# A change to a kernel

A Trainium2 kernel in raw Bass. Each change is traced through the code before it is run; then its result is given, and at the end why.

## The inputs

From the reference program:

~~~python
kernel_name = 'mk_xattn_ffn_d2_seqx_r4_0a30f8'
~~~

The reference program's inputs, by name, type and shape:

~~~text
x: float32 [16, 112, 256]
ctx_1024: float32 [16, 375, 256]
mask_BxS_bk1: bool [16, 112]
L0_xattn_Wq: float32 [256, 1024]
L0_xattn_Wk: float32 [256, 1024]
L0_xattn_Wv: float32 [256, 1024]
L0_xattn_Wo: float32 [1024, 256]
L0_xattn_bo: float32 [256]
L0_ffn_gate_w: float32 [2, 256]
L0_ffn_w1: float32 [2, 256, 1024]
L0_ffn_b1: float32 [2, 1024]
L0_ffn_w2: float32 [2, 1024, 256]
L0_ffn_b2: float32 [2, 256]
L0_ffn_sw1: float32 [256, 1024]
L0_ffn_sb1: float32 [1024]
L0_ffn_sw2: float32 [1024, 256]
L0_ffn_sb2: float32 [256]
L1_ffn_weight_int8: int8 [256, 256]
L1_ffn_weight_scale: float32 [256, 1]
L1_ffn_bias: float32 [256]
~~~

## The kernel

This version passes the check below. Parts that the changes do not touch are left out, as marked.

~~~python
from contextlib import ExitStack
import concourse.bass as bass
from concourse import mybir
F32 = mybir.dt.float32
F32R = mybir.dt.float32r
BF16 = mybir.dt.bfloat16
I8 = mybir.dt.int8
U8 = mybir.dt.uint8
I32 = mybir.dt.int32
ALU = mybir.AluOpType
ACT = mybir.ActivationFunctionType
AX = mybir.AxisListType
P = 128
# ... lines 14 to 20 left out
def split_products(pairs):
    (a_hi, a_lo), (b_hi, b_lo) = pairs
    return ((a_hi, b_hi), (a_hi, b_lo), (a_lo, b_hi))
def positive(value):
    return value > 0 if isinstance(value, int) else True
def build_program(nc, x, ctx_t, ctx_n, row_mask, wq, wk, wv, wo, bo, gate, ffn_up, ffn_b1, ffn_down, ffn_b2,
                  w_int8, w_scale, q_bias, out):
    S, B, D = x.shape
    KT = D // P
    C = ctx_n.shape[1]
    CP = C + C % 2
    JT = 3
    CJ = C // JT
    INNER = wq.shape[2]
    DH = 64
    H = INNER // DH
    HH = H // 2
    PAIRS = HH // 2
    HID = ffn_up.shape[3]
    MT = HID // P
    SCALE = DH ** -0.5
    XSCALE = D ** -0.5
    assert JT * CJ == C and CJ <= P and S <= P and INNER == 2 * 512 and H * S <= 4 * 512
    GB = 4
    NG = B // GB
# ... lines 46 to 52 stand in the diff
        def sem(name):
            return ctx.enter_context(nc.semaphore(name))
        bank = [ctx.enter_context(nc.psum_tensor(f"bank{i}", [P, 512], F32)) for i in range(8)]
        bank_b = [bank[6 + i][:, :].bitcast(BF16) for i in range(2)]
        heads_bank = [bank[6], bank[7]]
        x_all = sb("x_all", [S, B, D])
        ident = sb("ident", [P, P])
        ident_b = sb("ident_b", [P, P], BF16)
        bo_row = sb("bo_row", [S, D])
        xn_t = sb("xn_t", [P, KT, B, S])
        class Norm:
            def __init__(self, name, n):
                self.stats = sb(f"{name}_stats", [S, n, 6])
                self.moments = sb(f"{name}_moments", [S, n, 2])
                self.var = sb(f"{name}_var", [S, n])
# ... lines 68 to 71 left out
                self.step = sem(f"{name}_step")
        norm1, norm2, norm3, norm4 = Norm("norm1", B), Norm("norm2", 1), Norm("norm3", GB), Norm("norm4", B)
        b1_col = sb("b1_col", [P, 3, MT])
        b2_part = sb("b2_part", [P, 3, KT])
        b2_col = sb("b2_col", [P, KT])
        gate_in = sb("gate_in", [P, KT, 2])
        gate_diff = sb("gate_diff", [P, KT])
        gate_rep = sb("gate_rep", [P, KT, P])
        mask_words = sb("mask_words", [S, B // 4], I32)
        mask_u8 = mask_words[:, :].bitcast(U8)
        mask_bias = sb("mask_bias", [S, B])
        neg_max = sb("neg_max", [S, 4])
        row_sum = sb("row_sum", [S, 4])
        row_rcp = sb("row_rcp", [S, 4])
        xn = [sb(f"xn{i}", [S, D])[:, :] for i in range(2)]
# ... lines 87 to 94 stand in the diff
            up_hi[e] = sb(f"up_hi{e}", [P, KT, HID], F32R, stack)
            up_lo[e] = sb(f"up_lo{e}", [P, KT, HID], F32R, stack)
            down_hi[e] = sb(f"down_hi{e}", [P, MT, D], F32R, stack)
            down_lo[e] = sb(f"down_lo{e}", [P, MT, D], F32R, stack)
        ffn_weights(SHARED, ctx)
        with ExitStack() as attn:
            wq_sb = sb("wq_sb", [P, KT, INNER], F32, attn)
            wk_hi, wk_lo = (sb(f"wk_{n}", [P, KT, INNER], F32R, attn) for n in ("hi", "lo"))
            wv_hi, wv_lo = (sb(f"wv_{n}", [P, KT, INNER], F32R, attn) for n in ("hi", "lo"))
            ctx_raw = sb("ctx_raw", [P, KT, CP], F32, attn)
            ctx_hi, ctx_lo = (sb(f"ctx_{n}", [P, KT, CP], F32R, attn) for n in ("hi", "lo"))
            k_stack, q_parts = [None, None], [None, None]
            k_stack[0] = sb("k_stack0", [P, HH, CP], F32R, attn)
            q_parts[0] = sb("q_parts0", [P, 2, 2, PAIRS, S], F32R, attn)
            wo_sb = sb("wo_sb", [P, H // 2, D], F32, attn)
            k_stack[1] = sb("k_stack1", [P, HH, CP], F32R, attn)
            q_parts[1] = sb("q_parts1", [P, 2, 2, PAIRS, S], F32R, attn)
# ... lines 112 to 118 stand in the diff
        ring_t = [r[:, JT * D:JT * D + KT * CP].rearrange("p (k c) -> p k c", k=KT) for r in ring]
        with ExitStack() as ffn:
            xs_hi, xs_lo = ([sb(f"xs_{n}{e}", [P, KT, GT], F32R, ffn) for e in range(3)] for n in ("hi", "lo"))
            not_one = sb("not_one", [P, GT], F32, ffn)
            hid = [sb(f"hid{i}", [P, GT], F32, ffn) for i in range(2)]
            hid_hi, hid_lo = ([sb(f"hid_{n}{i}", [P, GT], F32R, ffn) for i in range(3)] for n in ("hi", "lo"))
            y_t = sb("y_t", [P, KT, GT], F32, ffn)
            xn_more = sb("xn_more", [P, 2 * D], F32, ffn)
            xn += [xn_more[0:S, i * D:(i + 1) * D] for i in range(2)]
            ffn_weights(EXPERT0, ffn)
            ffn_weights(EXPERT1, ffn)
        spare = [r[:, JT * D + KT * CP:] for r in stage]
        energy = [r[0:S, 0:C] for r in spare]
        attn_p = energy
        y_flat = y_t[:, :, :].rearrange("p k n -> p (k n)")
        xq_t = [y_flat[:, i * KT * S:(i + 1) * KT * S].rearrange("p (k s) -> p k s", k=KT) for i in range(2)]
        attn_t = [r[0:CJ, 0:JT * S].rearrange("p (j s) -> p j s", j=JT) for r in (xn_more, y_flat[:, 2 * KT * S:])]
        x_biased = sb("x_biased", [S, B, D])
        ratio = [sb(f"ratio{i}", [S, GB * D]) for i in range(2)]
        xi = [sb(f"xi{i}", [S, GB, D], BF16) for i in range(2)]
        xi_t = [sb(f"xi_t{i}", [P, 2 * GB, S], BF16) for i in range(2)]
        wi = sb("wi", [P, KT, D], BF16)
        abs_row = sb("abs_row", [S, 1])
        abs_all = sb("abs_all", [S, 1])
        x_scale_rcp = sb("x_scale_rcp", [S, 1])
        x_scale = sb("x_scale", [S, 1])
        ratio_scale = sb("ratio_scale", [S, B])
        ratio_shift = sb("ratio_shift", [S, B])
        mean_rstd = sb("mean_rstd", [S, B])
        result = [r[0:S, 0:GB * D] for r in ring]
# ... lines 149 to 154 stand in the diff
        stage_loaded = [sem(f"stage_loaded{i}") for i in range(2)]
        weights_hi = sem("weights_hi")
        weights_split = sem("weights_split")
        ctx_loaded = sem("ctx_loaded")
        ctx_rounded = sem("ctx_rounded")
        ctx_split = sem("ctx_split")
        consts = sem("consts")
        pool_step = sem("pool_step")
        xn_ready = [sem(f"xn_ready{i}") for i in range(3)]
        xn_turned = [sem(f"xn_turned{i}") for i in range(3)]
        xn_t_ready = [sem(f"xn_t_ready{i}") for i in range(3)]
        q_doubled = sem("q_doubled")
        bo_added = sem("bo_added")
        proj_ready = [sem(f"proj_ready{i}") for i in range(2)]
        proj_used = [sem(f"proj_used{i}") for i in range(2)]
        hi_ready = sem("hi_ready")
        scores_ready = sem("scores_ready")
        max_ready = sem("max_ready")
        exp_ready = sem("exp_ready")
        rcp_ready = sem("rcp_ready")
        probs_ready = sem("probs_ready")
        turned_ready = sem("turned_ready")
# ... lines 177 to 182 stand in the diff
        gate_ready = sem("gate_ready")
        not_one_ready = sem("not_one_ready")
        xs_step = sem("xs_step")
        xs_ready = sem("xs_ready")
        up_ready = sem("up_ready")
        relu_ready = sem("relu_ready")
        hid_rounded = sem("hid_rounded")
        hid_ready = sem("hid_ready")
        down_ready = sem("down_ready")
        y_ready = sem("y_ready")
        y_turned = sem("y_turned")
        y_added = sem("y_added")
        ring_n_loaded = [sem(f"ring_n_loaded{i}") for i in range(4)]
        ring_t_loaded = [sem(f"ring_t_loaded{i}") for i in range(4)]
        energy_ready = sem("energy_ready")
# ... lines 198 to 226 left out
        WO_STEP = 4
# ... lines 228 to 240 left out
        def split_unit(first, project, u, c, s):
            if s == 0:
                return None if first and c == 0 else (u, HH - 1, c)
            return (u + 1, s - 1, 1 - c) if project else None
        def halves(b, last):
            return [(0, 2 * b, True, b), (1, 2 * b + 1, not last, b + 1)]
        PIECES = []
        for c in range(2):
            for src, hi, lo in ((wk, wk_hi, wk_lo), (wv, wv_hi, wv_lo)):
                half = slice(512 * c, 512 * c + 512)
                PIECES.append((src[:, :, half], hi[:, :, half], lo[:, :, half],
                               stage[len(PIECES) % 2][:, 1024 * c:1024 * c + 1024]
                               .rearrange("p (a b) -> p a b", a=KT)))
        FFN_PIECE = len(PIECES)
        for e in range(3):
            for src, hi, lo in ((ffn_up[e], up_hi[e], up_lo[e]), (ffn_down[e], down_hi[e], down_lo[e])):
# ... lines 257 to 263 stand in the diff
            def load_piece(i):
                src, _, _, place = PIECES[i]
                if i >= FFN_PIECE:
                    eng.wait_ge(weights_split, i - 1)
                eng.dma_start(place, src).then_inc(half_loaded[i] if i < FFN_PIECE else stage_loaded[i % 2], 16)
            def load_wq(c):
                half = slice(512 * c, 512 * c + 512)
                eng.dma_start(wq_sb[:, :, half], wq[:, :, half]).then_inc(wq_loaded[c], 16)
            eng.dma_start(x_all[:, 0:GB, :], x[:, 0:GB, :]).then_inc(x_loaded[0], 16)
            eng.wait_ge(consts, 1)
            eng.dma_start(ctx_raw[:, :, 0:C], ctx_t[0]).then_inc(ctx_loaded, 16)
            load_piece(0)
            load_wq(0)
            load_piece(1)
            load_piece(2)
            load_wq(1)
            eng.dma_start(bo_row[:, :], bo.rearrange("(a n) -> a n", a=1).broadcast_to([S, D])) \
               .then_inc(bo_loaded, 16)
            load_piece(3)
# ... lines 283 to 285 left out
            eng.dma_start(wo_sb[:, :, :], wo).then_inc(wo_loaded, 16)
# ... lines 287 to 289 left out
                    here, there = slice(DH * e, DH * e + DH), slice(DH - DH * e, 2 * DH - DH * e)
                    eng.dma_start(q_parts[c][there, e].bitcast(F32), q_parts[c][here, e].bitcast(F32)) \
                       .then_inc(q_doubled, 16)
            def batch(b):
                double_q(2 * b + 1, 1)
                double_q(2 * b + 2, 0)
                eng.wait_ge(ctx_split, b + 2)
                eng.dma_start(ctx_raw[:, :, 0:C], ctx_t[b + 2]).then_inc(ctx_loaded, 16)
            double_q(0, 0)
            load_piece(FFN_PIECE)
            load_piece(FFN_PIECE + 1)
            batch(0)
            eng.dma_start(b1_col[:, :, :], ffn_b1).then_inc(small_loaded, 16)
            eng.dma_start(b2_part[:, :, :], ffn_b2).then_inc(small_loaded, 16)
            eng.dma_start(gate_in[:, :, :], gate).then_inc(small_loaded, 16)
# ... lines 305 to 323 stand in the diff
                eng.dma_start(ring_t[r][:, :, 0:C], ctx_t[b]).then_inc(ring_t_loaded[r], 16)
            eng.wait_ge(weights_split, len(PIECES))
            for r in range(4):
                load_ring_t(r, r)
                load_ring_n(r, r)
            with eng.Fori(1, B // 4) as q:
                for r in range(4):
                    eng.wait_ge(energy_ready, 4 * q + r - 3)
                    load_ring_t(4 * q + r, r)
                    eng.wait_ge(mix_ready, 4 * q + r - 3)
                    load_ring_n(4 * q + r, r)
            for i in range(NG):
                for j in range(2):
                    if (i, j) in VECTOR_SUMS:
                        eng.wait_ge(vector_result_ready, VECTOR_SUMS.index((i, j)) + 1)
# ... lines 339 to 341 left out
                    eng.dma_start(out[:, b:b + 2, :], result[i][:, 2 * D * j:2 * D * j + 2 * D]
# ... lines 343 to 345 left out
        def _(eng):
# ... lines 347 to 357 left out
            def batch(b, last=False):
                for c, u, project, _ in halves(b, last):
                    for s in range(HH):
                        g, r = HH * u + s, s % 4
# ... lines 362 to 364 left out
                        eng.tensor_tensor(probs[r][:, :], probs[r][:, :], row_rcp[:, r:r + 1].broadcast_to([S, C]),
# ... lines 366 to 385 left out
            for i in range(NG):
                for j in range(2):
# ... lines 388 to 391 left out
                    half = result[i][:, 2 * D * j:2 * D * j + 2 * D]
# ... lines 393 to 395 left out
        def _(eng):
            def piece_hi(i):
                _, hi, _, place = PIECES[i]
                if i < FFN_PIECE:
                    eng.wait_ge(half_loaded[i], 16)
                else:
                    eng.wait_ge(stage_loaded[i % 2], 16 * ((i - FFN_PIECE) // 2 + 1))
                eng.activation(hi, place, ACT.Copy).then_inc(weights_hi, 1)
            def tokens_out(which, b, psum):
                eng.wait_ge(xn_turned[which], b + 1)
                eng.activation(xn_t[:, :, b, :], psum[:, 0:KT * S].rearrange("p (k s) -> p k s", k=KT), ACT.Copy) \
                   .then_inc(xn_t_ready[which], 1)
            def unit(f, k, cf):
                eng.wait_ge(proj_ready[k % 2], unit_count(f, k))
                if k == Q_UNIT:
                    ps = bank[0][:, 0:PAIRS * S].rearrange("p (a s) -> p a s", a=PAIRS)
                    for e in range(2):
                        rows = slice(DH * e, DH * e + DH)
                        q = eng.activation(q_parts[cf][rows, e, 0], ps[rows], ACT.Copy, scale=SCALE)
                    q.then_inc(hi_ready, 1)
                elif k < V_UNIT:
                    for e in range(2):
                        rows = slice(DH * e, DH * e + DH)
                        o = eng.activation(k_stack[cf][rows, 2 * (k - K_UNIT) + e, :], bank[k % 2][rows, 0:CP],
                                           ACT.Copy)
                    o.then_inc(hi_ready, 1)
                else:
                    eng.activation(v_sb[cf][:, k - V_UNIT, :], bank[k % 2][0:CJ, :], ACT.Copy) \
# ... lines 424 to 430 stand in the diff
                eng.wait_ge(turned_ready, g + 1)
                eng.activation(probs_t[1][:, :, :], bank[5][0:CJ, 0:JT * S].rearrange("p (j s) -> p j s", j=JT),
                               ACT.Copy).then_inc(probs_t_ready[1], 1)
            def batch(b, first=False, last=False):
                for c, u, project, _ in halves(b, last):
                    for s in range(HH):
                        g = HH * u + s
                        r = (HH * c + s) % 4
                        leaving = split_unit(first, project, u, c, s)
                        if leaving:
                            unit(*leaving)
                        if s == NORM_STEP + 1 and c == 0 and not last:
                            tokens_out(0, b + 1, heads_bank[1])
                        if s == NORM_STEP + 1 and c == 1 and not first:
                            tokens_out(1, b - 1, heads_bank[0])
                        if s == 3 and not (first and c == 0):
                            heads_out(u - 1, 1 - c)
                        eng.wait_ge(max_ready, g + 1)
                        eng.activation(probs[r][:, :], bank[2 + s % 2][0:S, 0:C], ACT.Exp,
                                       bias=neg_max[:, r:r + 1], accum_out=row_sum[:, r:r + 1]) \
                           .then_inc(exp_ready, 1)
                        if s % 2 == 1 and not (first and c == 0 and s < 2):
# ... lines 453 to 458 stand in the diff
            tokens_out(0, 0, heads_bank[0])
            piece_hi(1)
            for k in range(4):
                unit(0, k, 0)
            piece_hi(2)
            unit(0, 4, 0)
            piece_hi(3)
            for k in range(V_UNIT, 8):
                unit(0, k, 0)
            batch(0, first=True)
            with eng.Fori(1, B - 1) as b:
                batch(b)
            batch(B - 1, last=True)
            probs_out(B * H - 1)
            heads_out(2 * B - 1, 1)
            def group_out(g):
                for i in range(2):
                    eng.wait_ge(xn_turned[2], 2 * g + i + 1)
                    for j in range(2):
                        o = eng.activation(xn_t[:, :, GB * g + 2 * i + j, :],
                                           bank[6 + i][:, j * KT * S:(j + 1) * KT * S]
                                           .rearrange("p (k s) -> p k s", k=KT), ACT.Copy)
                    o.then_inc(xn_t_ready[2], 1)
            def query(t, j):
                eng.activation(xq_t[j % 2], xn_t[:, :, t, :], ACT.Copy, scale=XSCALE).then_inc(query_ready, 1)
# ... lines 484 to 494 left out
            def attn_out(t, j, tail=False):
                eng.wait_ge(p2_turned, t + 1)
                eng.activation(attn_t[j % 2], attention_banks(j, tail)[1][0:CJ, 0:JT * S]
                               .rearrange("p (j s) -> p j s", j=JT), ACT.Copy).then_inc(p2_t_ready, 1)
            def relus(g, first=False):
                t0 = GB * (g - 1)
                for n in range(STAGES):
# ... lines 502 to 516 left out
                    if first and n in SPLIT_STAGES:
                        piece_hi(EXPERT_PIECE + SPLIT_STAGES.index(n))
                    if first and n == TOKENS_STAGE:
                        tokens_out(1, B - 1, heads_bank[0])
# ... lines 521 to 549 left out
            def ratios(i):
                if i >= 2:
                    eng.wait_ge(clip_ready, i - 1)
                for j in range(GB // 2 if i == 0 else 0, GB):
                    b = GB * i + j
                    o = eng.activation(ratio[i % 2][:, j * D:(j + 1) * D], x_all[:, b, :], ACT.Identity,
                                       scale=ratio_scale[:, b:b + 1], bias=ratio_shift[:, b:b + 1])
                o.then_inc(ratio_ready, 1)
            def xi_out(i):
# ... lines 559 to 561 left out
                eng.activation(xi_t[i % 2][:, :, :], bank_b[i % 2][:, 0:2 * GB * S]
                               .rearrange("p (a s) -> p a s", a=2 * GB), ACT.Copy).then_inc(xi_t_ready, 1)
# ... lines 564 to 570 left out
        def _(eng):
            def piece_lo(i):
                _, hi, lo, place = PIECES[i]
                eng.wait_ge(weights_hi, i + 1)
                eng.tensor_tensor(lo, place, hi.bitcast(F32), ALU.subtract).then_inc(weights_split, 1)
            def split_ctx(b):
                if not (isinstance(b, int) and b == 0):
# ... lines 578 to 580 left out
                eng.tensor_tensor(ctx_lo[:, :, :], ctx_raw[:, :, :], ctx_hi[:, :, :].bitcast(F32), ALU.subtract) \
# ... lines 582 to 615 left out
            def normalise(which, norm, b, j, dest):
                return eng.tensor_scalar(dest, x_all[:, b, :], norm.moments[:, j, 0:1],
                                         norm.rstd[:, bass.ds(j, 1)], ALU.subtract, ALU.mult) \
# ... lines 619 to 624 left out
            def unit_lo(f, k, cf):
                eng.wait_ge(hi_ready, hi_count(f, k))
                if k == Q_UNIT:
                    ps = bank[0][:, 0:PAIRS * S].rearrange("p (a s) -> p a s", a=PAIRS)
                    for e in range(2):
                        rows = slice(DH * e, DH * e + DH)
                        q = eng.scalar_tensor_tensor(out=q_parts[cf][rows, e, 1], in0=ps[rows], scalar=SCALE,
                                                     in1=q_parts[cf][rows, e, 0].bitcast(F32),
                                                     op0=ALU.mult, op1=ALU.subtract)
                    q.then_inc(proj_used[0], 1)
                else:
                    for e in range(2):
                        here, there = slice(DH * e, DH * e + DH), slice(DH - DH * e, 2 * DH - DH * e)
                        h = 2 * (k - K_UNIT) + e
                        o = eng.tensor_tensor(k_stack[cf][there, h, :], bank[k % 2][here, 0:CP],
                                              k_stack[cf][here, h, :].bitcast(F32), ALU.subtract)
                    o.then_inc(proj_used[k % 2], 1)
            def rcp(g, r):
                eng.wait_ge(exp_ready, g + 1)
                eng.reciprocal(row_rcp[:, r:r + 1], row_sum[:, r:r + 1]).then_inc(rcp_ready, 1)
            def probs_out(g):
# ... lines 646 to 651 stand in the diff
                   .then_inc(x_added, 1)
            def split_shared(g):
                src = xn_t[:, :, bass.ds(GB * g, GB), :].rearrange("p k b s -> p k (b s)")
                eng.tensor_copy(xs_hi[SHARED][:, :, :], src).then_inc(xs_step, 1)
                eng.wait_ge(xs_step, 3 * g + 1)
                eng.tensor_tensor(xs_lo[SHARED][:, :, :], src, xs_hi[SHARED][:, :, :].bitcast(F32), ALU.subtract) \
                   .then_inc(xs_ready, 1)
            def choose_experts(g):
                eng.wait_ge(gate_ready, g + 1)
                eng.tensor_scalar(not_one[:, :], (bank[1] if isinstance(g, int) and g == 0 else bank[5])[:, 0:GT], 0.0, None, ALU.is_le).then_inc(not_one_ready, 1)
            def batch(b, first=False, last=False):
                for c, u, project, bf in halves(b, last):
                    for s in range(HH):
                        g = HH * u + s
                        n = HH * c + s
# ... lines 667 to 670 left out
                        eng.wait_ge(scores_ready, g + 1)
                        eng.tensor_reduce(neg_max[:, n % 4:n % 4 + 1], bank[2 + s % 2][0:S, 0:C], AX.X, ALU.max,
                                          negate=True).then_inc(max_ready, 1)
                        leaving = split_unit(first, project, u, c, s)
                        if leaving and leaving[1] < V_UNIT:
                            unit_lo(*leaving)
                        if project and c == 1 and s == 0:
                            eng.wait_ge(proj_ready[1], unit_count(u, 7))
                            split_ctx(b + 1)
                        if s == WO_STEP + 1 and not (first and c == 0):
                            eng.wait_ge(bo_added, b if c == 0 else b + 1)
                            x_update(b - 1 if c == 0 else b, u - 1, 1 - c)
                        if s == WO_STEP and c == 0 and not last:
                            normalise(0, norm1, b + 1, b + 1, xn[0])
                        if first:
# ... lines 686 to 693 stand in the diff
                            split_shared(0)
                        if last and c == 1 and s == 4:
                            choose_experts(0)
                        if s % 2 == 0 and not (first and n < 2):
                            probs_out(g - 2)
            def norm2_waits(b, c, s):
                if (c, s) == (0, WO_STEP + 2):
                    eng.wait_ge(x_added, 2 * b + 2)
                if (c, s) == (0, WO_STEP + 3):
                    eng.wait_ge(norm2.step, (2 + NORM_OPS) * b + 1)
            def norm2_steps(b, c, s):
                base = (2 + NORM_OPS) * b
                if (c, s) == (0, WO_STEP + 2):
                    norm_stats(norm2, 0, b)
                if (c, s) == (0, WO_STEP + 3):
# ... lines 709 to 735 left out
                unit_lo(0, k, 0)
            piece_lo(2)
            norm_batches(norm1, 2 + NORM_OPS, 1, GB - 1)
            batch(0, first=True)
            with eng.Fori(1, B - 1) as b:
                batch(b)
            eng.wait_ge(small_loaded, 16 * SMALL_LOADS)
            eng.tensor_tensor(gate_diff[:, :], gate_in[:, :, 1], gate_in[:, :, 0], ALU.subtract).then_inc(gate_step, 1)
            eng.tensor_tensor(b2_col[:, :], b2_part[:, 0, :], b2_part[:, 1, :], ALU.add).then_inc(gate_step, 1)
            eng.wait_ge(gate_step, 2)
            eng.tensor_tensor(b2_col[:, :], b2_col[:, :], b2_part[:, 2, :], ALU.add).then_inc(gate_step, 1)
            eng.tensor_copy(gate_rep[:, :, :], gate_diff[:, :].rearrange("p (k a) -> p k a", a=1)
                            .broadcast_to([P, KT, P])).then_inc(gate_step, 1)
            eng.tensor_scalar(mask_bias[:, :], mask_u8, 1.0, NEG_BIG, ALU.subtract, ALU.mult).then_inc(mask_ready, 1)
            batch(B - 1, last=True)
# ... lines 751 to 756 stand in the diff
                    x_update(B - 1, 2 * B - 1, 1)
                    eng.wait_ge(x_added, 2 * B)
                    norm_stats(norm2, 0, B - 1)
                    eng.wait_ge(norm2.step, base + 1)
                    norm_moments(norm2, 0)
                if NORM2_STAGE <= n < NORM2_STAGE + 3:
                    i = 5 * (n - NORM2_STAGE)
                    for i in range(i, min(i + 5, NORM_OPS)):
                        norm_op(norm2, base + 2, i, slice(0, 1))
                if n == NORM2_STAGE + 3:
                    eng.wait_ge(norm2.step, base + 2 + NORM_OPS)
                    normalise(1, norm2, B - 1, 0, xn[1])
            def mask_expert0(g):
                eng.wait_ge(not_one_ready, g + 1)
                eng.wait_ge(xs_ready, 3 * g + 1)
# ... lines 772 to 776 left out
            def mask_expert1(g):
                eng.wait_ge(xs_ready, 3 * g + 2)
                for part in (xs_hi, xs_lo):
                    o = eng.tensor_tensor(part[EXPERT1][:, :, :], part[SHARED][:, :, :].bitcast(F32),
                                          part[EXPERT0][:, :, :].bitcast(F32), ALU.subtract)
# ... lines 782 to 789 left out
            def update(t, j, tail=False):
                eng.wait_ge(mix_ready, t + 1)
                eng.wait_ge(rcp2_ready, t + 1)
                eng.scalar_tensor_tensor(out=x_all[:, t, :], in0=attention_banks(j, tail)[2][0:S, 0:D],
# ... lines 794 to 802 left out
            def hidden(g, first=False, last=False):
                t0 = GB * (g - 1)
                for n in range(STAGES):
                    if not first:
                        norm3_waits(g - 1, n)
                        for j in attending(n, 1):
                            largest(t0 + j, j)
                        for j in attending(n, 2):
                            rcp2(t0 + j, j)
                        for j in attending(n, 4):
                            update(t0 + j, j)
                    eng.wait_ge(relu_ready, STAGES * g + n + 1)
                    eng.tensor_copy(hid_hi[n % 3][:, :], hid[n % 2][:, :]).then_inc(hid_rounded, 1)
                    eng.wait_ge(hid_rounded, STAGES * g + n + 1)
                    eng.tensor_tensor(hid_lo[n % 3][:, :], hid[n % 2][:, :], hid_hi[n % 3][:, :].bitcast(F32),
                                      ALU.subtract).then_inc(hid_ready, 1)
                    if first:
# ... lines 820 to 826 stand in the diff
                    if not first:
                        if n == UPDATE_STAGE:
                            y_update(g - 1)
                        norm3_steps(g - 1, n)
                        for j in attending(n, 4):
                            eng.wait_ge(x2_added, t0 + j + 1)
                            last_stats(t0 + j)
                    if n == GATE_STAGE + 1 and not last:
                        choose_experts(g + 1)
                    if n == MT + 2 and not last:
                        split_shared(g + 1)
                    if n == 2 * MT + 2 and not last:
                        mask_expert0(g + 1)
                if first:
                    eng.wait_ge(xn_t_ready[1], B)
                if not last:
# ... lines 843 to 901 left out
            for i in range(NORM_OPS):
# ... lines 903 to 905 left out
                if i == 10:
                    eng.wait_ge(extreme_step, 2 * B)
                    for e in range(2):
                        eng.tensor_tensor(extreme[:, e, :], extreme[:, e, :], norm4.moments[:, :, 0],
                                          ALU.subtract).then_inc(extreme_step, 1)
# ... lines 911 to 928 left out
                   .then_inc(scale_step, 1)
            def ratio_of(b):
                return eng.tensor_scalar(ratio[0][:, b * D:(b + 1) * D], x_all[:, b, :], norm4.moments[:, b, 0:1],
                                         ratio_scale[:, b:b + 1], ALU.subtract, ALU.mult)
            eng.wait_ge(scale_step, 6)
            for b in range(GB // 2):
                ratio_of(b).then_inc(clipped, 1)
            def quantise(i):
                eng.wait_ge(ratio_ready, i + 1)
                eng.wait_ge(clipped, GB // 2 + i)
                eng.tensor_scalar(ratio[i % 2][:, :], ratio[i % 2][:, :], QMAX, -QMAX - 1.0, ALU.min, ALU.max) \
                   .then_inc(clipped, 1)
                eng.wait_ge(clipped, GB // 2 + i + 1)
                if i >= 2:
                    eng.wait_ge(xi_turned, i - 1)
# ... lines 944 to 954 stand in the diff
                        eng.wait_ge(scaled_ready, 2 * i + j + 1)
                        eng.wait_ge(bias_added, 2 * i + j + 1)
                        half = result[i][:, 2 * D * j:2 * D * j + 2 * D]
                        eng.tensor_tensor(half, half, x_biased[:, GB * i + 2 * j:GB * i + 2 * j + 2, :]
                                          .rearrange("s a d -> s (a d)"), ALU.add).then_inc(vector_result_ready, 1)
            for i in range(NG):
                quantise(i)
                if i >= 2:
                    rescale(i - 2)
            rescale(NG - 2)
            rescale(NG - 1)
        @block.tensor
        def _(eng):
            def turn_tokens(which, b, psum):
                eng.wait_ge(xn_ready[which], b + 1)
# ... lines 970 to 972 left out
            def unit(f, k, cf, bf):
                if positive(unit_count(f, k) - 1):
                    eng.wait_ge(proj_used[k % 2], unit_count(f, k) - 1)
                if k == Q_UNIT:
                    if cf == 0:
                        eng.wait_ge(xn_t_ready[0], bf + 1)
                    for p in range(PAIRS):
                        for kt in range(KT):
                            col = (PAIRS * cf + p) * P
                            m = eng.matmul(bank[0][:, p * S:(p + 1) * S], wq_sb[:, kt, col:col + P],
                                           xn_t[:, kt, bf, :], start=(kt == 0), stop=(kt == KT - 1))
                else:
# ... lines 985 to 987 left out
                    for kt in range(KT):
                        if k < V_UNIT:
                            col = (PAIRS * cf + k - K_UNIT) * P
# ... lines 991 to 998 left out
                        for wp, ap in split_products((w, a)):
                            m = eng.matmul(dest, wp, ap, start=(n == 0), stop=(n == 3 * KT - 1))
# ... lines 1001 to 1018 left out
                t.then_inc(turned_ready, 1)
            def mix_values(g, u, c, s, tokens_turned=None):
                if s == 0:
                    for k in range(V_UNIT, 8):
                        eng.wait_ge(proj_used[k % 2], unit_count(u, k))
                    if positive(u - 1):
                        eng.wait_ge(x_added, u - 1)
                    if c == 0 and positive(u - 2):
                        eng.wait_ge(xn_t_ready[1], tokens_turned)
                    if c == 1:
                        eng.wait_ge(xn_t_ready[0], tokens_turned)
                eng.wait_ge(probs_t_ready[s % 2], HH // 2 * u + s // 2 + 1)
                rows = slice(DH * (s % 2), DH * (s % 2) + DH)
                for j in range(JT):
                    m = eng.matmul(heads_bank[c][rows, (s // 2) * S:(s // 2 + 1) * S],
                                   v_sb[c][:, j, s * DH:(s + 1) * DH], probs_t[s % 2][:, j, :],
# ... lines 1035 to 1046 stand in the diff
                    m = eng.matmul((bank[1] if isinstance(g, int) and g == 0 else bank[5])[:, 0:GT], gate_rep[:, k, :],
                                   xn_t[:, k, bass.ds(GB * g, GB), :].rearrange("p b s -> p (b s)"),
                                   start=(k == 0), stop=(k == KT - 1))
                m.then_inc(gate_ready, 1)
            def batch(b, first=False, last=False):
                for c, u, project, bf in halves(b, last):
                    for s in range(HH):
                        g, n = HH * u + s, HH * c + s
                        scores(g, u, c, s)
                        if last and c == 1 and s == 2:
                            eng.wait_ge(gate_step, 4)
                            eng.wait_ge(proj_used[1], unit_count(u, 7))
                            gate_difference(0)
                        if project:
                            if first and c == 0 and s == 0:
                                eng.wait_ge(wq_loaded[1], 16)
                            if first and c == 0 and s == K_UNIT:
                                eng.wait_ge(weights_split, 3)
                            if first and c == 0 and s == V_UNIT:
                                eng.wait_ge(weights_split, 4)
                            unit(u + 1, s, 1 - c, bf)
                        if s == WO_STEP and not (first and c == 0):
# ... lines 1069 to 1071 left out
                        if s == NORM_STEP and c == 0 and not last:
                            turn_tokens(0, b + 1, heads_bank[1])
                        if s == NORM_STEP and c == 1 and not first:
                            turn_tokens(1, b - 1, heads_bank[0])
                        if not (first and n < 2):
                            turn_probs(g - 2, (n - 2) % 4)
                        if not (first and n < 3):
                            back = s < 3
                            turned = (B if last else b + 2) if c == 1 else b - 1
                            mix_values(g - 3, u - 1 if back else u, (1 - c) if back else c, (s - 3) % HH, turned)
            eng.wait_ge(consts, 3)
            turn_tokens(0, 0, heads_bank[0])
            eng.wait_ge(wq_loaded[0], 16)
            unit(0, 0, 0, 0)
            eng.wait_ge(weights_split, 1)
            for k in range(K_UNIT, V_UNIT):
                unit(0, k, 0, 0)
            eng.wait_ge(weights_split, 2)
# ... lines 1090 to 1095 left out
            G = B * H
# ... lines 1097 to 1101 left out
            def turn_y(g):
                if positive(g):
                    eng.wait_ge(x2_added, GB * g)
                for i in range(2):
                    eng.wait_ge(y_ready, KT * g + KT)
                    for j in range(2):
                        for k in range(KT):
                            t = eng.transpose(bank[6 + i][0:S, j * D + k * P:j * D + (k + 1) * P],
                                              y_t[:, k, (2 * i + j) * S:(2 * i + j + 1) * S], ident[:, :])
                    t.then_inc(y_turned, 1)
            def down(g, n):
# ... lines 1113 to 1116 left out
                if isinstance(g, int) and g == 0 and m == 0 and e > 0:
                    eng.wait_ge(weights_split, FFN_PIECE + 2 + 2 * e)
                for k in range(KT):
                    w = [t[e][:, m, k * P:(k + 1) * P] for t in (down_hi, down_lo)]
                    for i, (wp, ap) in enumerate(split_products((w, (hid_hi[n % 3][:, :], hid_lo[n % 3][:, :])))):
                        mm = eng.matmul(bank[3 + k][:, 0:GT], wp, ap, start=(n == 0 and i == 0),
# ... lines 1123 to 1153 left out
            def mix_context(g, j, tail=False):
# ... lines 1155 to 1160 left out
                for i in range(JT):
                    m = eng.matmul(attention_banks(j, tail)[2][0:S, 0:D], attn_t[j % 2][:, i, :],
                                   ring_n[j][:, i, :], start=(i == 0), stop=(i == JT - 1))
                m.then_inc(mix_ready, 1)
            def feed_forward(g, first=False, last=False):
                for n in range(STAGES):
                    e, m = divmod(n, MT)
                    if m == 0:
                        eng.wait_ge(xs_ready, 3 * g + e + 1)
                        if isinstance(g, int) and g == 0:
                            eng.wait_ge(weights_split, FFN_PIECE + 1 + 2 * e)
# ... lines 1172 to 1174 left out
                    for k in range(KT):
                        w = [t[e][:, k, m * P:(m + 1) * P] for t in (up_hi, up_lo)]
                        for wp, ap in split_products((w, (xs_hi[e][:, k, :], xs_lo[e][:, k, :]))):
                            mm = eng.matmul(bank[n % 3][:, 0:GT], wp, ap, start=(i == 0), stop=(i == 3 * KT - 1))
# ... lines 1179 to 1183 left out
                    if first and n == TOKENS_STAGE:
                        turn_tokens(1, B - 1, heads_bank[0])
# ... lines 1186 to 1228 left out
            def products(i):
# ... lines 1230 to 1232 left out
                for h in range(2):
                    if i >= 2:
                        eng.wait_ge(scaled_ready, 2 * (i - 2) + h + 1)
                    for j in range(2):
                        for k in range(KT):
                            m = eng.matmul(bank[2 * (i % 2) + h][0:S, j * D:(j + 1) * D],
# ... lines 1239 to 1246 left out
def kernel(**inputs):
# ... lines 1248 to 1258 left out
    laid = {
# ... lines 1260 to 1276 left out
        "w_scale": np.asarray(inputs["L1_ffn_weight_scale"])[:, 0],
# ... lines 1278 to 1290 left out
~~~

## The check

Each version is built for the chip and then run in the instruction-level simulator with its race detector on. The run must end, and the outputs must be finite and agree with the reference within bounds. A version can fail by a data race, a semaphore race, a deadlock, NaN or inf, wrong values, a read of memory that it has not written, or a refusal by the build. The simulator fills memory that was never written with NaN and refuses most reads of bytes that still belong to an earlier tile.

## Change 1, to the kernel above

~~~diff
--- before.py
+++ after.py
@@ -46,7 +46,7 @@
     GT = GB * S
     STAGES = 3 * MT
     SHARED, EXPERT0, EXPERT1 = 0, 1, 2
-    SMALL_LOADS = 9
+    SMALL_LOADS = 7
     with ExitStack() as ctx:
         def sb(name, shape, dt=F32, stack=ctx):
             return stack.enter_context(nc.sbuf_tensor(name, shape, dt))
@@ -87,8 +87,12 @@
         extreme = sb("extreme", [S, 2, B])
         wi_words = sb("wi_words", [P, KT, D // 4], I32)
         wi_raw = wi_words[:, :, :].rearrange("p k n -> p (k n)").bitcast(I8)
-        ws_row = sb("ws_row", [S, 2, D])
+        with ExitStack() as shared:
+            heads_lo = sb("heads_lo", [P, PAIRS, S], F32R, shared)
+        ws_row = sb("ws_row", [S, 2 * D])[:, :]
         qb_row = sb("qb_row", [S, 2, D])
+        with ExitStack() as shared:
+            wo_hi, wo_lo = (sb(f"wo_{n}", [P, H // 2, D], F32R, shared) for n in ("hi", "lo"))
         stage = [sb(f"stage{i}", [P, 2048]) for i in range(2)]
         up_hi, up_lo, down_hi, down_lo = {}, {}, {}, {}
         def ffn_weights(e, stack):
@@ -112,7 +116,9 @@
             v_sb = [sb(f"v{c}", [CJ, JT, 512], F32, attn) for c in range(2)]
             probs = [sb(f"probs{i}", [S, C], F32, attn) for i in range(4)]
             probs_t = [sb(f"probs_t{i}", [CJ, JT, S], F32, attn) for i in range(2)]
-            heads_t = sb("heads_t", [P, PAIRS, S], F32, attn)
+            with ExitStack() as shared:
+                heads_t = sb("heads_t", [P, PAIRS, S], F32, shared)
+            heads_hi = sb("heads_hi", [P, PAIRS, S], F32R, attn)
         ring_more = [sb(f"ring_more{i}", [P, JT * D + KT * CP]) for i in range(2)]
         ring = [stage[0][:, :], stage[1][:, :], ring_more[0][:, :], ring_more[1][:, :]]
         ring_n = [r[0:CJ, 0:JT * D].rearrange("p (j d) -> p j d", j=JT) for r in ring]
@@ -149,6 +155,7 @@
         x_loaded = [sem(f"x_loaded{i}") for i in range(2)]
         small_loaded = sem("small_loaded")
         bo_loaded = sem("bo_loaded")
+        ws_loaded = sem("ws_loaded")
         wq_loaded = [sem(f"wq_loaded{c}") for c in range(2)]
         wo_loaded = sem("wo_loaded")
         half_loaded = [sem(f"half_loaded{i}") for i in range(4)]
@@ -177,6 +184,9 @@
         probs_t_ready = [sem(f"probs_t_ready{i}") for i in range(2)]
         heads_ready = sem("heads_ready")
         heads_t_ready = sem("heads_t_ready")
+        heads_split = sem("heads_split")
+        wo_rounded = sem("wo_rounded")
+        wo_split = sem("wo_split")
         wo_ready = sem("wo_ready")
         x_added = sem("x_added")
         gate_step = sem("gate_step")
@@ -257,7 +267,7 @@
                 PIECES.append((src, hi[:, :, :], lo[:, :, :], stage[len(PIECES) % 2][:, :]
                                .rearrange("p (a b) -> p a b", a=src.shape[1])))
         EXPERT_PIECE = FFN_PIECE + 2
-        SPLIT_STAGES = (0, 4, 8, 12)
+        SPLIT_STAGES = (4, 6, 10, 12)
         VECTOR_SUMS = [(2, 1), (3, 1)]
         @block.sync
         def _(eng):
@@ -305,19 +315,19 @@
             eng.dma_start(mask_words[:, :], row_mask).then_inc(small_loaded, 16)
             eng.dma_start(wi_words[:, :, :], w_int8).then_inc(small_loaded, 16)
             for j in range(2):
-                eng.dma_start(ws_row[:, j, :], w_scale.rearrange("(a n) -> a n", a=1).broadcast_to([S, D])) \
-                   .then_inc(small_loaded, 16)
                 eng.dma_start(qb_row[:, j, :], q_bias.rearrange("(a n) -> a n", a=1).broadcast_to([S, D])) \
                    .then_inc(small_loaded, 16)
-            for i in range(EXPERT_PIECE, EXPERT_PIECE + 2):
-                load_piece(i)
             with eng.Fori(1, B - 2) as b:
                 batch(b)
             double_q(2 * B - 3, 1)
             double_q(2 * B - 2, 0)
             double_q(2 * B - 1, 1)
-            for i in range(EXPERT_PIECE + 2, len(PIECES)):
+            eng.wait_ge(wo_ready, 2 * B)
+            for i in range(EXPERT_PIECE, len(PIECES)):
                 load_piece(i)
+            for j in range(2):
+                eng.dma_start(ws_row[:, j * D:(j + 1) * D],
+                              w_scale.rearrange("(a n) -> a n", a=1).broadcast_to([S, D])).then_inc(ws_loaded, 16)
             def load_ring_n(b, r):
                 eng.dma_start(ring_n[r], ctx_n[b].rearrange("(j p) d -> p j d", j=JT)).then_inc(ring_n_loaded[r], 16)
             def load_ring_t(b, r):
@@ -424,7 +434,7 @@
                        .then_inc(proj_used[k % 2], 1)
             def heads_out(u, c):
                 eng.wait_ge(heads_ready, HH * (u + 1))
-                eng.activation(heads_t[:, :, :],
+                eng.activation((heads_t if isinstance(u, int) and u == 0 else heads_hi)[:, :, :],
                                heads_bank[c][:, 0:PAIRS * S].rearrange("p (a s) -> p a s", a=PAIRS), ACT.Copy) \
                    .then_inc(heads_t_ready, 1)
             def probs_out(g):
@@ -453,6 +463,10 @@
                             probs_out(g - 2)
                         if first and s == WO_STEP:
                             piece_hi(FFN_PIECE + c)
+                        if first and c == 1 and s == WO_STEP + 2:
+                            eng.wait_ge(weights_split, FFN_PIECE + 2)
+                            eng.wait_ge(wo_loaded, 16)
+                            eng.activation(wo_hi[:, :, :], wo_sb[:, :, :], ACT.Copy).then_inc(wo_rounded, 1)
             eng.wait_ge(ctx_loaded, 16)
             eng.activation(ctx_hi[:, :, :], ctx_raw[:, :, :], ACT.Copy).then_inc(ctx_rounded, 1)
             piece_hi(0)
@@ -646,6 +660,11 @@
                 eng.wait_ge(turned_ready, g + 1)
                 eng.tensor_copy(probs_t[0][:, :, :], bank[4][0:CJ, 0:JT * S].rearrange("p (j s) -> p j s", j=JT)) \
                    .then_inc(probs_t_ready[0], 1)
+            def heads_rest(u, c):
+                eng.wait_ge(heads_t_ready, u + 1)
+                eng.tensor_tensor(heads_lo[:, :, :],
+                                  heads_bank[c][:, 0:PAIRS * S].rearrange("p (a s) -> p a s", a=PAIRS),
+                                  heads_hi[:, :, :].bitcast(F32), ALU.subtract).then_inc(heads_split, 1)
             def x_update(b, u, c):
                 eng.wait_ge(wo_ready, u + 1)
                 eng.tensor_tensor(x_all[:, b, :], x_all[:, b, :], heads_bank[c][0:S, 0:D], ALU.add) \
@@ -686,8 +705,14 @@
                             norm1_steps(n)
                             if n == 3:
                                 piece_lo(3)
+                        if s == 3 and not (first and n <= HH):
+                            heads_rest(u - 1, 1 - c)
                         if first and s == WO_STEP + 1:
                             piece_lo(FFN_PIECE + c)
+                        if first and c == 1 and s == WO_STEP + 3:
+                            eng.wait_ge(wo_rounded, 1)
+                            eng.tensor_tensor(wo_lo[:, :, :], wo_sb[:, :, :], wo_hi[:, :, :].bitcast(F32), ALU.subtract) \
+                               .then_inc(wo_split, 1)
                         if not first:
                             norm2_steps(b - 1, c, s)
                         if last and c == 1 and s == 2:
@@ -751,6 +776,7 @@
             G = B * H
             rcp(G - 1, 3)
             probs_out(G - 2)
+            heads_rest(2 * B - 1, 1)
             def finish_attention(n):
                 base = (2 + NORM_OPS) * (B - 1)
                 if n == SUM_STAGE:
@@ -820,7 +846,7 @@
                         finish_attention(n)
                     if first and n == 3:
                         mask_expert0(0)
-                    if first and n == 7:
+                    if first and n == 9:
                         mask_expert1(0)
                     if first and n - 1 in SPLIT_STAGES:
                         piece_lo(EXPERT_PIECE + SPLIT_STAGES.index(n - 1))
@@ -944,11 +970,13 @@
                 eng.tensor_scalar(xi[i % 2][:, :, :].rearrange("s g d -> s (g d)"), ratio[i % 2][:, :],
                                   ROUND_MAGIC, ROUND_MAGIC, ALU.add, ALU.subtract).then_inc(clip_ready, 1)
             def rescale(i):
+                if i == 0:
+                    eng.wait_ge(ws_loaded, 32)
                 for j in range(2):
                     eng.wait_ge(acc_ready, 2 * i + j + 1)
                     eng.scalar_tensor_tensor(out=result[i][:, 2 * D * j:2 * D * j + 2 * D],
                                              in0=bank[2 * (i % 2) + j][0:S, :], scalar=x_scale[:, 0:1],
-                                             in1=ws_row[:, :, :].rearrange("s a d -> s (a d)"),
+                                             in1=ws_row,
                                              op0=ALU.mult, op1=ALU.mult).then_inc(scaled_ready, 1)
                 for j in range(2):
                     if (i, j) in VECTOR_SUMS:
@@ -1035,12 +1063,23 @@
                                    start=(j == 0), stop=(j == JT - 1))
                 m.then_inc(heads_ready, 1)
             def project_out(u, c):
-                eng.wait_ge(heads_t_ready, u + 1)
+                out_bank = heads_bank[c][0:S, 0:D]
                 if isinstance(u, int) and u == 0:
+                    eng.wait_ge(heads_t_ready, 1)
                     eng.wait_ge(wo_loaded, 16)
-                for p in range(PAIRS):
-                    m = eng.matmul(heads_bank[c][0:S, 0:D], heads_t[:, p, :], wo_sb[:, PAIRS * c + p, :],
-                                   start=(p == 0), stop=(p == PAIRS - 1))
+                    for p in range(PAIRS):
+                        m = eng.matmul(out_bank, heads_t[:, p, :], wo_sb[:, PAIRS * c + p, :],
+                                       start=(p == 0), stop=(p == PAIRS - 1))
+                else:
+                    eng.wait_ge(heads_split, u)
+                    eng.wait_ge(wo_split, 1)
+                    n = 0
+                    for p in range(PAIRS):
+                        w = [t[:, p, :] for t in (heads_hi, heads_lo)]
+                        a = [t[:, PAIRS * c + p, :] for t in (wo_hi, wo_lo)]
+                        for wp, ap in split_products((w, a)):
+                            m = eng.matmul(out_bank, wp, ap, start=(n == 0), stop=(n == 3 * PAIRS - 1))
+                            n += 1
                 m.then_inc(wo_ready, 1)
             def gate_difference(g):
                 for k in range(KT):
~~~

### Trace

1. Hunks in order.
- `SMALL_LOADS` 9 to 7, the count behind the wait on `small_loaded`.
- `heads_lo` (F32R) is allocated in a stack that closes at once. `ws_row` [S, 2D] follows and reuses those bytes.
- `wo_hi` and `wo_lo` (F32R) are allocated in a stack that closes at once. `stage` follows and reuses those bytes.
- `heads_t` is allocated in a closed stack. `heads_hi` follows with the same shape and takes the same bytes.
- New semaphores: `ws_loaded`, `heads_split`, `wo_rounded`, `wo_split`.
- `SPLIT_STAGES` becomes (4, 6, 10, 12).
- Sync: the `ws_row` loads and all four expert pieces move behind `wait_ge(wo_ready, 2 * B)`.
- Scalar: `heads_out` writes `heads_t` for u = 0, otherwise `heads_hi`. A new copy fills `wo_hi`.
- Vector: new `heads_rest`, a new write of `wo_lo`, a final `heads_rest(2 * B - 1, 1)`, `mask_expert1(0)` moves from n = 7 to n = 9, and `rescale` waits on `ws_loaded`.
- Tensor: `project_out` uses split products for u ≥ 1.

2. Sizes. INNER = 1024 and DH = 64 give H = 16, HH = 8, PAIRS = 4. A stage slice of 1024 columns holds KT × 512, so KT = 2 and D = 256. An FFN piece fills 2048 columns, so HID = 1024, MT = 8, STAGES = 24. `wo_hi` and `wo_lo` are 8 × 256 × 4 = 8 KiB each, the size of `stage[0]` and `stage[1]`: `wo_hi` lies over `stage[0]` and `wo_lo` over `stage[1]`. `heads_lo` is 16·S bytes, at most 2048, and `ws_row` is 2048 bytes. All three overlays reuse bytes, so SBUF use does not grow.

3. `small_loaded`. The printed loads are `b1_col`, `b2_part`, `gate_in`, `mask_words`, `wi_words` and two of `qb_row`: seven, so the wait for 112 is the full count. `ws_loaded` gets two increments of 16 and is waited on at 32, also the full count.

4. First writes of the overlays on `stage`. FFN_PIECE = 4. Piece 4 uses `stage[0]`, piece 5 `stage[1]`. `piece_lo(4)` runs at c = 0, s = 5 and `piece_lo(5)` at c = 1, s = 5, bringing `weights_split` to 6. Does `wo_hi` overwrite a piece still being read? The scalar engine waits `weights_split ≥ FFN_PIECE + 2` = 6 at c = 1, s = 6, which covers every earlier reader of both stages. `wo_lo` is written behind `wo_rounded ≥ 1`, which follows that wait. `wo_sb` is read behind `wo_loaded`, directly on scalar and through `wo_rounded` on vector.

5. When is `wo_split` first needed? `project_out(u - 1, ...)` belongs to s = WO_STEP; its call lies in lines left out. u = 0 is projected at first batch, c = 1, s = 4, on the plain path. u = 1 is projected in the loop at b = 1, c = 0, s = 4, after vector raised `wo_split` at c = 1, s = 7 of the first batch. No cycle arises there.

6. Count of `heads_split`. The guard is `s == 3 and not (first and n <= HH)` with n = HH·c + s. The split path waits `heads_split ≥ u`, which presumes one increment for each of u = 1, 2, and so on, and none for u = 0.
- First batch, c = 0, s = 3: n = 3 ≤ 8, skipped.
- First batch, c = 1, s = 3: n = 11, and 11 ≤ 8 is false. `heads_rest(0, 0)` runs and `heads_split` becomes 1.
- b = 1, c = 0, s = 3: `heads_rest(1, 1)` brings it to 2.
- In general `heads_rest(u)` brings it to u + 1, one more than the wait asks.

7. The extra call `heads_rest(0, 0)`. It waits `heads_t_ready ≥ 1`, then reads `heads_bank[0]` (bank 6) columns 0 to 4·S and `heads_hi`. For u = 0 `heads_out` wrote `heads_t`; nothing has been written under the name `heads_hi` before this read, and the bytes belong to `heads_t`, the earlier tensor. The check refuses most reads of bytes that still belong to an earlier tile. This read occurs on every schedule.

8. The same call against the tensor engine. `project_out(0, 0)` waits on `heads_t_ready ≥ 1` and `wo_loaded`, then writes `heads_bank[0][0:S, 0:D]`. Both engines are released by the same increment, and the u = 0 path has no wait on `heads_split`. Vector reads bank 6 while TensorE writes it, with nothing between them. The Trainium skill, "PSUM — Partial Sum Buffer", states that two engines on one bank and quadrant at once collide. This is a data race, detectable once the second of the two accesses executes.

9. Which comes first? If vector runs `heads_rest(0, 0)` before the matmul, the stale `heads_hi` read is met with no conflicting access yet seen on bank 6. If the matmul runs first, the vector instruction carries both faults: `in0` is the raced bank and `in1` the stale tensor. On the tensor side, s = 4 first does `scores(12)`, with waits left out, and `unit(2, 4, 0, 1)`, which waits on `proj_used[0]` and issues six matmuls, before the projection. Vector at s = 3 does a reduce and `unit_lo(2, 2, 0)`, then `heads_rest`. The unit at s = 4 needs bank 0 freed from unit k = 2, which is that same `unit_lo` on vector at s = 3. Vector therefore reaches `heads_rest` directly after releasing TensorE, with six matmuls still ahead of the projection. `heads_t_ready` comes from scalar at s = 3, after its own `unit`, which precedes `unit_lo`; the copy is short. The vector read most likely executes first.

10. Later units. `project_out(1, 1)` waits `heads_split ≥ 1`, already met by the extra call. It reads `heads_hi` without any wait on `heads_t_ready`, reads `heads_lo` from the previous unit, and writes bank 7 unordered against `heads_out(1, 1)` and `heads_rest(1, 1)`. The same holds for b in the middle and for u = 2B − 1. These are further races and wrong sums, all met after step 7.

11. Moved loads. `wo_ready ≥ 2B` follows the last read of `wo_hi`, `wo_lo` and `heads_lo` by TensorE, so pieces 6 and 7 and `ws_row` land after them. Piece 8 waits `weights_split ≥ 7`, piece 9 waits 8. `piece_hi` runs at n = 4, 6, 10, 12 and `piece_lo` at 5, 7, 11, 13, giving 7, 8, 9, 10. `feed_forward` needs 7 at n = 8 and 9 at n = 16; `down` needs 8 and 10 for its stages 8 and 16. Each is produced earlier. `mask_expert1(0)` at n = 9 precedes the wait `xs_ready ≥ 3` at n = 16. The place of the last `project_out` is in lines left out.

12. Operands. `heads_rest` has one PSUM input and writes F32R to SBUF from vector. The split matmuls take F32R on both sides with output from partition 0 and 256 columns, inside one bank. Whether the builder accepts a semaphore count four higher cannot be summed, since lines 198 to 226 are left out.

13. Forecast. The guard `n <= HH` lets `heads_rest(0, 0)` through. Its read of `heads_hi`, never written under that name, is certain on every schedule and lies in the first faulty instruction. The race on bank 6 is also real but is completed by the matmul, which step 9 places later; the races of step 10 come later still. The expected first failure is the read of bytes that still hold `heads_t`, with a data race as the second candidate.

Verdict before the run: it reads memory that it has not written, or goes out of bounds (chance of passing: 3 in 100).

### Result

The version read memory that it had not written, or went out of bounds.

~~~text
RuntimeError: Attempt to read data for sbuf tensor heads_hi (id: 83) accessed memory that's potentially conflicting with
  - heads_t (line 52, 
~~~

## Trying a fix

Steps 6 and 7 found it: the added guard "n <= HH" admits n = 11, so "heads_rest(0, 0)" reads "heads_hi", tensor 83 of the cut message, over bytes of "heads_t". Skipping the whole first batch also restores the count that "wait_ge(heads_split, u)" presumes.

~~~diff
--- before.py
+++ after.py
@@ -706,5 +706,5 @@
                             if n == 3:
                                 piece_lo(3)
-                        if s == 3 and not (first and n <= HH):
+                        if s == 3 and not first:
                             heads_rest(u - 1, 1 - c)
                         if first and s == WO_STEP + 1:
~~~

The first "heads_rest" is now for u = 1, behind "heads_t_ready" at 2, so "heads_hi" is written before its read. The count becomes u after unit u, ending at 2B - 1, which closes the races of steps 8 and 10. Remaining risk is a second fault the first one hid: the place of the last "project_out" against the moved loads is left out, and the overlays on "stage" have not yet been exercised through the whole run. Chance of passing: 87 in 100.

The patched version passed the check.

The run confirms that `if s == 3 and not first` closes the refused read and that the build and the simulator accept the rest of the change; the patched version was not run on a chip. The patch cures the fault and adds no wait. It gives up only a surplus call, so no overlap and no part of the change. The moved loads and the overlays on `stage` passed with it, but no run tested them alone. The printed code shows no second place to mend.

## Why change 1 failed

The deciding rule is the check's: most reads of bytes that still belong to an earlier tile are refused, the vector engine's read of `heads_hi` among them. Before the change, `heads_out` wrote `heads_t` for every unit, and `project_out` read it behind `heads_t_ready >= u + 1`, so each read followed its write under a single name. The call `heads_rest(0, 0)` kept the wait, `heads_t_ready` at 1, but it read `heads_hi`, a name under which nothing had been written.

A chip could be harmed too (not run). The stale bytes are real data, but the extra increment releases each later projection one unit early. The Trainium skill, "PSUM — Partial Sum Buffer", states that two engines on one bank and quadrant at once collide and give wrong data.

The trace in hindsight. Steps 6 and 7 decided it.

Step 9 is unsupported in "reaches `heads_rest` directly after releasing TensorE": `norm1_steps(n)`, under `if first:`, is called with n = 11 between `unit_lo(2, 2, 0)` and `heads_rest`. Its body is not printed, so that ordering was a guess. The first result shows only that the stale read was reported first.

Steps 5 and 11 rested on the left-out calls of `project_out`; the pass of the patched version shows that their place causes no deadlock or race there. It also settles the doubt of step 12: the build accepted four more semaphores. The races of steps 8 and 10 were never reported by a run. The fix credits the restored count with closing both, but the race of step 8 goes because the surplus call itself is gone; the count closes those of step 10.

To carry over. When a change gives the first unit of a pipelined loop its own path and buffer, evaluate every new skip guard with the real indices of that unit. Then count the new semaphore's increments against its wait, since one extra call can both read an unwritten overlay and satisfy every later wait too early.
